# A change to a kernel

A Trainium2 kernel in raw Bass. Each change is traced through the code before it is run; then its result is given, and at the end why.

## The inputs

From the reference program:

~~~python
kernel_name = 'mk_flamingo_gated_d1_seqx_r4_4d35fd'
~~~

The reference program's inputs, by name, type and shape:

~~~text
x: float32 [16, 128, 512]
ctx_2048: float32 [16, 128, 512]
g_xattn: float32 [1]
g_ffn: float32 [1]
L0_ffn_w_router: float32 [512, 16]
L0_ffn_w_gate: float32 [16, 512, 256]
L0_ffn_w_up: float32 [16, 512, 256]
L0_ffn_w_down: float32 [16, 256, 512]
L0_ffn_w_sh_gate: float32 [512, 1408]
L0_ffn_w_sh_up: float32 [512, 1408]
L0_ffn_w_sh_down: float32 [1408, 512]
L0_ffn_w_sh_expert_gate: float32 [512, 1]
~~~

## The kernel

This version passes the check below. Parts that the changes do not touch are left out, as marked.

~~~python
from contextlib import ExitStack
import concourse.bass as bass
from concourse import mybir
F32 = mybir.dt.float32
F32R = mybir.dt.float32r
U32 = mybir.dt.uint32
I32 = mybir.dt.int32
ALU = mybir.AluOpType
ACT = mybir.ActivationFunctionType
AX_X = mybir.AxisListType.X
P = 128
class Group:
    def __init__(self, q, r):
        self.q, self.r, self.g = q, r, 4 * r + q
    def known(self):
        return isinstance(self.r, int)
    def at_least(self, n):
# ... lines 18 to 23 stand in the diff
        self.n, self.ex = n, ex
        self.order = n if n < self.BEFORE_EXPERTS else n + ex.NE
        self.j = self.order % 2
        self.tiles = 1 if n == 0 else ex.FE // P
        self.width = self.tiles * P
        self.at = 0 if n == 0 else (n - 1) * ex.FE + ex.HALF
    def unit(self, t):
        return 4 * self.n + t
    def tile(self, t, f):
        return t if self.tiles == 1 else 2 * self.unit(t) - 4 + f
    def slot(self, t, f):
# ... lines 35 to 37 left out
    def piece(self, tile, i):
        at = i * self.ex.PIECE
        return tile[:, at:at + (self.ex.KC * self.width if i < 2 else self.tiles * self.ex.D)]
class Experts:
    TERMS = ((0, 0), (1, 0), (0, 1))
    PIECE = 1024
    def __init__(self, sem, yn_t, ws, we, w_raw, w_split, g_ps, u_ps):
        self.NE, self.D, self.FE = we[0].shape
        self.FS = ws[0].shape[1]
        self.KC = self.D // P
# ... lines 48 to 57 left out
    def half(self, j, a):
        at = (2 * j + a) * 3 * self.PIECE
        return self.w_split[:, at:at + 3 * self.PIECE]
    def load_chunk(self, eng, c, landed):
        cols = slice(c.at, c.at + c.width)
        for i in range(2):
            eng.dma_start(c.piece(self.w_raw, i).rearrange("p (k f) -> p k f", k=self.KC),
# ... lines 65 to 67 left out
    def load_expert(self, eng, e, landed):
        both = self.w_raw[:, 0:2 * self.PIECE].rearrange("p (k c) -> p k c", k=self.KC)
# ... lines 70 to 74 left out
    def first_products(self, pe, c, t, f, piece):
        i = c.slot(t, f)
        dst, done = ((self.g_ps, self.g_done), (self.u_ps, self.u_done))[piece]
        n = 0
        for k in range(self.KC):
            for a, b in self.TERMS:
                w = c.piece(self.half(c.j, a), piece).rearrange("p (k f) -> p k f", k=self.KC)
                mm = pe.matmul(dst[i], w[:, k, f * P:(f + 1) * P], self.yn_t[:, b, k, t * self.SPAN:(t + 1) * self.SPAN],
                               start=(n == 0), stop=(n == 3 * self.KC - 1))
                n += 1
        mm.then_inc(done, 1)
def gated_block(nc, x, ctx_in, g_xattn, g_ffn, w_router, w_gate, w_up, w_down, ws_gate, ws_up, ws_down, w_eg, out):
    B, TOK, D = x.shape
    NE, _, FE = w_gate.shape
    FS = ws_gate.shape[1]
    HEADS = 8
    HD = TOK // HEADS
    HG = 4
    GR = HG * HD
    NG = B * HEADS // HG
    KC = D // P
    SCALE = float(HD) ** -0.5
    EPS = 1e-5
# ... lines 98 to 100 left out
    assert TOK == P and D == 512 and KC == 4 and HG * 32 == P and NG == 32 and FE == 256 and TOP == KC
    with ExitStack() as whole:
        def sem(name):
            return whole.enter_context(nc.semaphore(name))
        def held(stack, name, shape, dt=F32):
            return stack.enter_context(nc.sbuf_tensor(name, shape, dt))
        y_all = held(whole, "y_all", [P, B * D])
        yn_t = held(whole, "yn_t", [P, 2, KC, B * TOK], F32R)
        ident = held(whole, "ident", [P, P])
        w_r = held(whole, "w_r", [P, KC, 32])
        tanh_g = held(whole, "tanh_g", [P, 2])
# ... lines 112 to 117 left out
        w_raw = held(whole, "w_raw", [P, 3 * KC * FE])
        w_split = held(whole, "w_split", [P, 2 * 2 * 3 * KC * FE], F32R)
# ... lines 120 to 122 left out
        sb = lambda name, shape, dt=F32: held(attn, name, shape, dt)
        ps = lambda name, shape, dt=F32: attn.enter_context(nc.psum_tensor(name, shape, dt))
        q_stack = early_stacks[0::2] + late_stacks[0::2]
        k_stack = early_stacks[1::2] + late_stacks[1::2]
        probs = sb("probs", [P, 2, HG, D])
        v_rows = [sb(f"v_rows{i}", [GR, D]) for i in range(2)]
        v_t = [sb(f"v_t{i}", [P, KC, HG, 32]) for i in range(2)]
        maxima = [sb(f"maxima{i}", [P, 4 * HG]) for i in range(2)]
        max_parts = [sb(f"max_parts{i}", [P, 2, 2, 8]) for i in range(2)]
        max_t = sb("max_t", [8 * HG, P], F32R)
        o_sb = sb("o_sb", [P, D])
        recip = sb("recip", [P, KC, HG, 1])
        attn_t = sb("attn_t", [P, KC, TOK])
# ... lines 136 to 150 stand in the diff
                     w_raw=w_raw, w_split=w_split,
# ... lines 152 to 160 stand in the diff
        fixed_rows = [sem(f"fixed_rows{i}") for i in range(4)]
        x_loaded = [sem(f"x_loaded{i}") for i in range(2)]
# ... lines 163 to 169 stand in the diff
        v_loaded = [sem(f"v_loaded{i}") for i in range(2)]
        res_loaded = [sem(f"res_loaded{i}") for i in range(2)]
        y_kept = [sem(f"y_kept{i}") for i in range(2)]
        yn_stored = sem("yn_stored")
        pool_waited = sem("pool_waited")
        sa_done = sem("sa_done")
        max_done = sem("max_done")
        vm_done = sem("vm_done")
        mhi_done, mlo_done, mt_done, vt_done = sem("mhi_done"), sem("mlo_done"), sem("mt_done"), sem("vt_done")
        sb_done = sem("sb_done")
        exp_done = sem("exp_done")
# ... lines 181 to 188 stand in the diff
        def batch_late(s):
            return 2 * s.r - 1 if s.q == 1 else 2 * s.r
        def has_back(s):
            return s.q % 2 == 0 and s.at_least(2)
        def has_late(s):
            return s.q % 2 == 1 and s.at_least(3)
        def prepared(s):
            return s.q % 2 == 0 and s.before(NG - 4)
        def slots(eng, slot):
            for g in range(7):
                slot(Group(g % 4, g // 4))
            with eng.Fori(1, 6) as i:
                for q in (3, 4, 5, 6):
                    slot(Group(q % 4, i + q // 4))
            for g in range(27, NG):
# ... lines 204 to 209 stand in the diff
        @block.sync
        def _(sp):
            def load_rows(b, j, waits):
                if waits:
                    sp.wait_ge(xn_done, b - 1)
# ... lines 215 to 224 left out
            def load_values(j, b, half):
                sp.dma_start(v_rows[j][:, :], ctx_in[b][half * GR:(half + 1) * GR, :]).then_inc(v_loaded[j], 16)
            def load_stack(i, b, half, n):
                for stack, stored, dram in ((k_stack, k_stored, k_dram), (q_stack, q_stored, q_dram)):
                    sp.wait_ge(stored[half_of_pair(i)], 32 * n + 32)
                    for hf in range(2):
                        src = dram[b][half * HG + 2 * hf:half * HG + 2 * hf + 2].rearrange("h e m d -> (e m) h d")
                        sp.dma_start(stack[i][64 * hf:64 * hf + ROWS, :, :].bitcast(F32), src).then_inc(stack_loaded[i], 16)
            def half_of_pair(i):
                return i // 2
            def store_max_rows(i, g):
                sp.wait_ge(mt_done, g + 1)
                for hf in range(2):
                    sp.dma_start(q_stack[i][64 * hf + ROWS:64 * hf + ROWS + 2, :, :].bitcast(F32),
                                 max_t[16 * hf:16 * hf + 16, :].bitcast(F32)).then_inc(max_rows[i], 16)
            for b in range(2):
                load_rows(b, b, False)
            for b in range(2):
                store_halves(b, b)
                for half in range(2):
                    sp.wait_ge(fixed_rows[2 * b + half], 1)
                    load_stack(2 * b + half, b, half, 0)
# ... lines 247 to 251 left out
            def keep_y(b, j):
                sp.wait_ge(yn_done, b + 1)
                sp.dma_start(y_all[:, bass.ds(b * D, D)], x_res[j][:, :]).then_inc(y_kept[j], 16)
                sp.dma_start(yn_dram[b], yn[:, :]).then_inc(yn_stored, 16)
            def slot(s):
                if s.before(NG - 2):
                    sp.wait_ge(vm_done, s.g + 1)
                    load_values(s.q % 2, 2 * s.r + s.q // 2 + 1, s.q % 2)
                if s.q % 2 == 0:
                    b, j = 2 * s.r + s.q // 2, s.q // 2
                    if s.at_least(4):
                        keep_y(b - 2, j)
                        sp.wait_ge(y_kept[j], 16 * s.r)
                    sp.dma_start(x_res[j][:, :], x[b]).then_inc(res_loaded[j], 16)
                if s.before(NG - 1):
# ... lines 267 to 269 left out
                if s.q % 2 == 1 and s.before(NG - 5):
                    load_rows(2 * s.r + 3 + s.q // 2, (s.q // 2 + 1) % 2, True)
                if s.before(NG - 4):
                    sp.wait_ge(sb_done, 16 * s.g + 16)
                    load_stack(s.q, 2 * s.r + 2 + s.q // 2, s.q % 2, s.r + 1)
            slots(sp, slot)
            sp.wait_ge(sb_done, 16 * (NG - 2))
# ... lines 277 to 282 left out
        @block.gpsimd
        def _(pool):
            def lower_keys(b, j):
# ... lines 286 to 293 stand in the diff
                deviation(b, j)
                pool.tensor_copy(k_hi[j][:, :], k_in[j]).then_inc(k_hi_done, 1)
                pool.wait_ge(rstd_done, b + 1)
                lower_keys(b, j)
                pool.tensor_scalar(xn[j][:, :], x_in[j], mean_var[j][:, 0:1], rstd[j][:, 0:1],
                                   ALU.subtract, ALU.mult).then_inc(xn_done, 1)
                pool.wait_ge(xn_done, b + 1)
                pool.wait_ge(q_stored[j], 32 * n)
                pool.sem_inc(pool_waited, 1)
                pool.tensor_copy(q_hi[j][:, :], xn[j][:, :]).then_inc(q_hi_done, 1)
                lower_queries(b, j)
            def lower_queries(b, j):
# ... lines 306 to 323 stand in the diff
            lower_keys(1, 1)
# ... lines 325 to 332 stand in the diff
                    pool.wait_ge(ynt_done, b)
                    pool.wait_ge(yn_stored, 16 * b)
                pool.sem_inc(pool_waited, 1)
                pool.tensor_scalar(yn[:, :], x_res[j][:, :], mean_var2[:, 0:1], rstd2[:, 0:1],
                                   ALU.subtract, ALU.mult).then_inc(yn_done, 1)
            def split_yn(b):
                at = bass.ds(b * TOK, TOK)
                pool.wait_ge(yn32_done, b + 1)
                pool.sem_inc(pool_waited, 1)
                pool.tensor_copy(yn_t[:, 0, :, at], yn32[:, :, :]).then_inc(ynhi_done, 1)
# ... lines 343 to 360 stand in the diff
        @block.scalar
        def _(act):
            act.wait_ge(k_loaded[0], 16)
            act.activation(k_hi[0][:, :], k_in[0], ACT.Copy).then_inc(k_hi_done, 1)
            def upper_queries(b, j):
                act.wait_ge(xn_done, b + 1)
                act.activation(q_hi[j][:, :], xn[j][:, :], ACT.Copy).then_inc(q_hi_done, 1)
            upper_queries(0, 0)
# ... lines 369 to 375 stand in the diff
            act.dma_start(g_raw[:, 0:1], g_xattn.partition_broadcast(P)).then_inc(s_small, 16)
            act.dma_start(g_raw[:, 1:2], g_ffn.partition_broadcast(P)).then_inc(s_small, 16)
            act.wait_ge(s_small, 64)
            act.activation(tanh_g[:, :], g_raw[:, :], ACT.Tanh).then_inc(s_tanh, 1)
            def copy_out(g):
                act.wait_ge(pv_done, 4 * g + 4)
# ... lines 382 to 417 stand in the diff
                               ACT.Copy).then_inc(ex.w_hi_done, 1)
            act.wait_ge(ex.w_loaded, 48)
            for i in range(2):
# ... lines 421 to 426 stand in the diff
            def statistics(j, n):
                dve.wait_ge(x_loaded[j], 16 * n + 16)
# ... lines 429 to 436 stand in the diff
                first_variance(j, j)
                dve.wait_ge(rstd_done, j + 1)
                dve.tensor_scalar(xn[j][:, :], x_in[j], mean_var[j][:, 0:1], rstd[j][:, 0:1],
                                  ALU.subtract, ALU.mult).then_inc(xn_done, 1)
                dve.wait_ge(q_hi_done, j + 1)
                dve.tensor_tensor(q_lo[j][:, :], xn[j][:, :], q_hi[j][:, :].bitcast(F32), ALU.subtract).then_inc(q_lo_done, 1)
            dve.wait_ge(s_tanh, 1)
# ... lines 444 to 462 stand in the diff
                    dve.wait_ge(back_done, b)
                dve.wait_ge(rc_done, g + 1)
# ... lines 465 to 551 stand in the diff
                    pe.wait_ge(vt_done, g + 1)
                    if not (isinstance(g, int) and g == 0):
                        pe.wait_ge(o_done, g)
                pe.wait_ge(exp_done, 16 * g + 4 * c + 4)
                for j in range(HG):
# ... lines 557 to 633 stand in the diff
            slots(pe, slot)
            by_values(3, NG - 1, KC - 1)
            pe.wait_ge(ex.w_lo_done, 1)
# ... lines 637 to 651 stand in the diff
def experts(nc, whole, sem, ex, y_all, yn_dram, ident, w_r, tanh_g, out):
    B, TOK, D = out.shape
    NE, FE, KC, SPAN, NT, HALF = ex.NE, ex.FE, ex.KC, ex.SPAN, ex.NT, ex.HALF
# ... lines 655 to 661 left out
    BUFFER = 6 * ex.PIECE
    assert HALF == P and NSH == 5 and FE == 2 * P and NT == 4 and TT == 4 and TOK == P and B == NE
    stack = whole.enter_context(ExitStack())
    def held(at, name, shape, dt=F32):
        return at.enter_context(nc.sbuf_tensor(name, shape, dt))
    sb = lambda name, shape, dt=F32: held(stack, name, shape, dt)
    ps = lambda name, shape, dt=F32: stack.enter_context(nc.psum_tensor(name, shape, dt))
    w_raw, w_split, g_ps, u_ps = ex.w_raw, ex.w_split, ex.g_ps, ex.u_ps
    RING = 10
    with ExitStack() as place:
# ... lines 672 to 678 left out
        before = held(place, "before", [P, P])
# ... lines 680 to 683 left out
    with ExitStack() as place:
        stage = [held(place, f"stage{i}", [P, D]) for i in range(4)]
        x_split = [held(place, f"x_split{i}", [P, 2, KC, P], F32R) for i in range(2)]
# ... lines 687 to 710 left out
    d_ps = [ps(f"d_ps{i}", [P, D]) for i in range(4)]
# ... lines 712 to 714 left out
    s_const, s_route, s_routed, s_etop, s_thg = (sem(n) for n in ("s_fconst", "s_route", "s_routed", "s_etop", "s_thg"))
# ... lines 716 to 740 left out
    def tiles_in_turn(eng, one):
        for i in range(2):
            one(i, i)
# ... lines 744 to 754 left out
    def _(sp):
# ... lines 756 to 788 left out
        rows = out.rearrange("b p d -> p b d")
# ... lines 790 to 798 left out
    def _(pool):
        def split(order):
# ... lines 801 to 804 left out
            for i in range(3):
                raw = w_raw[:, i * ex.PIECE:(i + 1) * ex.PIECE]
                hi, lo = (ex.half(order % 2, a)[:, i * ex.PIECE:(i + 1) * ex.PIECE] for a in range(2))
                pool.tensor_copy(hi, raw).then_inc(w_hi_done, 1)
                pool.wait_ge(w_hi_done, 3 * order + i + 1)
                pool.tensor_tensor(lo, raw, hi.bitcast(F32), ALU.subtract).then_inc(w_lo_done, 1)
# ... lines 811 to 833 left out
        pool.iota(ids[:, :, :], pattern=[[1, NE], [0, B]], base=0, channel_multiplier=0,
                  allow_small_or_imprecise_dtypes=True).then_inc(s_const, 1)
        pool.iota(bound[:, :, :], pattern=[[0, NE], [P, 16]], base=0, channel_multiplier=0,
                  allow_small_or_imprecise_dtypes=True).then_inc(s_const, 1)
        pool.iota(number[:, :], pattern=[[0, 1]], base=0, channel_multiplier=1,
                  allow_small_or_imprecise_dtypes=True).then_inc(s_const, 1)
        pool.memset(ones[:, :], 1.0).then_inc(s_const, 1)
        pool.memset(restart[:, :], 1.0).then_inc(s_const, 1)
        pool.memset(sign[:, :], 1.0).then_inc(s_const, 1)
        pool.wait_ge(s_const, 6)
        pool.memset(restart[:, :].rearrange("p (e b) -> p e b", b=B)[:, :, 0:1], 0.0).then_inc(s_const, 1)
        pool.memset(sign[:, :].rearrange("p (e o) -> p e o", o=2)[:, :, 1:2], -1.0).then_inc(s_const, 1)
        pool.memset(bound[:, :, 0:1], -1.0).then_inc(s_const, 1)
        pool.affine_select(out=before[:, :], in_=ones[:, :], compare_op=ALU.is_gt, fill=0.0,
                           base=0, pattern=[[1, P]], channel_multiplier=-1).then_inc(s_const, 1)
# ... lines 849 to 868 left out
        for e in range(2, NE + 1):
# ... lines 870 to 872 left out
            pool.sem_inc(w_free, 1)
# ... lines 874 to 884 left out
    def _(act):
        def hidden(c):
            for t in range(NT):
                for f in range(c.tiles):
# ... lines 889 to 892 left out
                    act.activation(th[i][:, :], g_ps[i], ACT.Tanh, scale=0.5).then_inc(th_done, 1)
# ... lines 894 to 896 left out
                    act.activation(h_split[t % 2][:, 0, f, :], hid[i][:, :], ACT.Copy).then_inc(h_hi_done, 1)
# ... lines 898 to 931 left out
        pair = [None]
# ... lines 933 to 949 left out
    def _(dve):
        n_steps = [0]
        def step(ins):
# ... lines 953 to 1002 left out
        def positions():
            dve.wait_ge(rank_kept, 1)
            count = upto[:, :].rearrange("p (e b) -> p e b", b=B)[:, :, B - 1:B]
            tiles, end, start, rows = few
# ... lines 1007 to 1134 left out
    def _(pe):
# ... lines 1136 to 1145 left out
        def router():
            for n, (a, k) in enumerate((a, k) for a in range(2) for k in range(KC)):
                for t in range(NT):
                    mm = pe.matmul(d_ps[3][32 * t:32 * t + 32, :], w_r[:, k, :],
                                   ex.yn_t[:, a, k, t * SPAN:(t + 1) * SPAN].bitcast(F32), start=(n == 0), stop=(n == 2 * KC - 1))
            mm.then_inc(router_done, 1)
        def turn_logits():
# ... lines 1153 to 1155 left out
            for i in range(TT):
                mm = pe.transpose(g_ps[0][:, i * P:(i + 1) * P], logits_t[:, i * P:(i + 1) * P], ident[:, :])
# ... lines 1158 to 1163 left out
        def turn_row2():
            pe.wait_ge(row2_done, 1)
            pe.wait_ge(acc_done, 4 * shared[1].unit(3))
            for i in range(2):
                mm = pe.matmul(d_ps[3][0:1, i * P:(i + 1) * P], row2[:, i:i + 1], ident[:, :], start=True, stop=True)
            mm.then_inc(row2_turned, 1)
        def down(c, t):
# ... lines 1171 to 1174 left out
            for i in range(TT):
# ... lines 1176 to 1187 left out
                for f in range(c.tiles):
                    for a, b in ex.TERMS:
                        w = c.piece(ex.half(c.j, b), 2).rearrange("p (k d) -> p k d", d=D)
                        mm = pe.matmul(d_ps[i][:, :], h_split[t % 2][:, a, f, i * P:(i + 1) * P], w[:, f, :],
# ... lines 1192 to 1207 left out
        def turn_rows(i, j):
# ... lines 1209 to 1213 left out
            for k in range(KC):
                mm = pe.transpose(xt_ps[j][:, k * P:(k + 1) * P], x_rows[j][:, k * P:(k + 1) * P], ident[:, :])
            mm.then_inc(xt_done, 1)
        def weights_of(i):
            need = pe.value_load(tables[0:1, bass.ds(i, 1)], min_val=3 * FIRST + 3, max_val=3 * (FIRST + NE))
            at = pe.value_load(tables[0:1, bass.ds(i + P, 1)], min_val=0, max_val=BUFFER)
            return need, at
        def up(i, j, weights):
            need, at = weights
# ... lines 1223 to 1227 left out
            for k in range(KC):
                for a, b in ex.TERMS:
                    mm = pe.matmul(gu_ps[j], x_split[j][:, b, k, :], w_split[:, bass.ds(at + (a * 3 * ex.PIECE + k * 2 * FE), 2 * FE)],
# ... lines 1231 to 1233 left out
        def turn_hidden(i, j):
# ... lines 1235 to 1239 left out
            for f in range(2):
                mm = pe.transpose(ht_ps[j][:, f * P:(f + 1) * P], e_hid[j][:, f * P:(f + 1) * P], ident[:, :])
            mm.then_inc(ht_done, 1)
        def down_rows(i, j):
            at = pe.value_load(tables[0:1, bass.ds(i + P, 1)], min_val=0, max_val=BUFFER)
# ... lines 1245 to 1248 left out
            for f in range(2):
                for a, b in ex.TERMS:
                    mm = pe.matmul(o_ps[j][:, :], h_rows[j][:, a, f, :], w_split[:, bass.ds(at + (b * 3 * ex.PIECE + 2 * ex.PIECE + f * D), D)],
# ... lines 1252 to 1254 left out
        pair = [None]
# ... lines 1256 to 1306 left out
~~~

## The check

Each version is built for the chip and then run in the instruction-level simulator with its race detector on. The run must end, and the outputs must be finite and agree with the reference within bounds. A version can fail by a data race, a semaphore race, a deadlock, NaN or inf, wrong values, a read of memory that it has not written, or a refusal by the build. The simulator fills memory that was never written with NaN and refuses most reads of bytes that still belong to an earlier tile.

## Change 1, to the kernel above

~~~diff
--- before.py
+++ after.py
@@ -18,6 +18,8 @@
         return not self.known() or self.g >= n
     def before(self, n):
         return not self.known() or self.g < n
+    def earlier(self):
+        return Group((self.q - 1) % 4, self.r if self.q else self.r - 1)
 class Chunk:
     BEFORE_EXPERTS = 4
     def __init__(self, n, ex):
@@ -136,15 +138,13 @@
         x_res = [sb(f"x_res{i}", [P, D]) for i in range(2)]
         yn = sb("yn", [P, D])
         yn32 = sb("yn32", [P, KC, TOK])
-        expo = sb("expo", [P, 1])
         g_raw = sb("g_raw", [P, 2])
         bn = sb("bn", [P, 2, 6])
         mean_var = [sb(f"mean_var{i}", [P, 2]) for i in range(2)]
-        var_eps = [sb(f"var_eps{i}", [P, 1]) for i in range(2)]
+        back = sb("back", [P, D])
         rstd = [sb(f"rstd{i}", [P, 1]) for i in range(2)]
         bn2 = sb("bn2", [P, 6])
         mean_var2 = sb("mean_var2", [P, 2])
-        var_eps2 = sb("var_eps2", [P, 1])
         rstd2 = sb("rstd2", [P, 1])
         x_in, k_in = ([y_all[:, b * D:(b + 1) * D] for b in (B - n, B - n + 1)] for n in (2, 4))
         ex = Experts(sem, yn_t, (ws_gate, ws_up, ws_down), (w_gate, w_up, w_down),
@@ -152,9 +152,8 @@
                      g_ps=[score_ps[:, i, 0, :] for i in range(2)], u_ps=[score_ps[:, i, 1, :] for i in range(2)])
         first_chunk = Chunk(0, ex)
         sa_ps = score_ps
-        sb_ps = ps("sb_ps", [P, 2, D])
+        sb_ps = ps("sb_ps", [P, 3, D])
         o_ps = ps("o_ps", [P, D])
-        m_ps = ps("m_ps", [P, D])
         q_dram, k_dram = (nc.dram_tensor(f"{n}_dram", (B, HEADS, HD, 3, D), F32, kind="Internal").ap() for n in "qk")
         yn_dram = nc.dram_tensor("yn_dram", (B, TOK, D), F32, kind="Internal").ap()
         s_const, s_small, s_tanh = sem("s_const"), sem("s_small"), sem("s_tanh")
@@ -163,7 +162,7 @@
         k_loaded = [sem(f"k_loaded{i}") for i in range(2)]
         k_stored = [sem(f"k_stored{i}") for i in range(2)]
         q_stored = [sem(f"q_stored{i}") for i in range(2)]
-        bn_done, mv_done, ve_done, rstd_done, xn_done = (sem(n) for n in ("bn_done", "mv_done", "ve_done", "rstd_done", "xn_done"))
+        bn_done, mv_done, rstd_done, xn_done = (sem(n) for n in ("bn_done", "mv_done", "rstd_done", "xn_done"))
         q_hi_done, q_lo_done, k_hi_done, k_lo_done = (sem(n) for n in ("q_hi_done", "q_lo_done", "k_hi_done", "k_lo_done"))
         stack_loaded = [sem(f"stack_loaded{i}") for i in range(4)]
         max_rows = [sem(f"max_rows{i}") for i in range(4)]
@@ -181,8 +180,8 @@
         pv_done = sem("pv_done")
         o_done = sem("o_done")
         ot_done, rc_done, norm_done = sem("ot_done"), sem("rc_done"), sem("norm_done")
-        back_done, y_done = sem("back_done"), sem("y_done")
-        bn2_done, mv2_done, ve2_done, rstd2_done, yn_done = (sem(n) for n in ("bn2_done", "mv2_done", "ve2_done", "rstd2_done", "yn_done"))
+        back_done, scaled_done, y_done = sem("back_done"), sem("scaled_done"), sem("y_done")
+        bn2_done, mv2_done, rstd2_done, yn_done = (sem(n) for n in ("bn2_done", "mv2_done", "rstd2_done", "yn_done"))
         ynt_done, yn32_done, ynhi_done, ynlo_done = (sem(n) for n in ("ynt_done", "yn32_done", "ynhi_done", "ynlo_done"))
         def batch_back(s):
             return 2 * s.r - 1 if s.q == 0 else 2 * s.r
@@ -204,6 +203,24 @@
                 slot(Group(g % 4, g // 4))
         def fix_rows(eng, i):
             eng.memset(k_stack[i][:, :, :].bitcast(F32), -1.0).then_inc(fixed_rows[i], 1)
+        PLACE = {6: 0, 7: 1, 0: 2, 1: 3, 2: 5, 3: 6, 4: 7, 5: 8}
+        OUTPUTS, VALUES, LAST = 4, 8, 17
+        def pair_of_unit(q, u):
+            return (q - (1 if u >= 6 else 2) + PLACE[u]) % 2
+        def pair_of_outputs(s):
+            return (s.q + OUTPUTS) % 2
+        def bank_of_score(e):
+            return e % 3 if e < VALUES else (e + 1) % 3
+        def units_of(s):
+            one, two = ((s.q + n) % 4 for n in (1, 2))
+            found = []
+            if s.known() and s.g == 0:
+                found += [(1, 1, 0, u) for u in (4, 5)]
+            if s.before(NG - 1):
+                found += [(one, s.g + 1, s.r + (s.q + 1) // 4, u) for u in (6, 7)]
+            if s.before(NG - 2):
+                found += [(two, s.g + 2, s.r + (s.q + 2) // 4, u) for u in range(6)]
+            return found
         def head(j):
             return j % 2, j // 2, 2 * (j % 2) + j // 2
         block = attn.enter_context(nc.Block())
@@ -286,8 +303,9 @@
                 pool.wait_ge(k_hi_done, b + 1)
                 pool.tensor_tensor(k_lo[j][:, :], k_in[j], k_hi[j][:, :].bitcast(F32), ALU.subtract).then_inc(k_lo_done, 1)
             def deviation(b, j):
-                pool.wait_ge(ve_done, b + 1)
-                pool.tensor_tensor(rstd[j][:, :], var_eps[j][:, :], expo[:, :], ALU.pow).then_inc(rstd_done, 1)
+                pool.wait_ge(mv_done, b + 1)
+                pool.sem_inc(pool_waited, 1)
+                pool.tensor_scalar(rstd[j][:, :], mean_var[j][:, 1:2], EPS, -0.5, ALU.add, ALU.pow).then_inc(rstd_done, 1)
             def prepare(b, j, n):
                 pool.wait_ge(k_loaded[j], 16 * n + 16)
                 pool.wait_ge(k_stored[j], 32 * n)
@@ -306,18 +324,17 @@
                 pool.wait_ge(q_hi_done, b + 1)
                 pool.tensor_tensor(q_lo[j][:, :], xn[j][:, :], q_hi[j][:, :].bitcast(F32), ALU.subtract).then_inc(q_lo_done, 1)
             pool.memset(ident[:, :], 0.0).then_inc(s_const, 1)
-            pool.memset(expo[:, :], -0.5).then_inc(s_const, 1)
             pool.memset(w_r[:, :, :], 0.0).then_inc(s_const, 1)
             fix_rows(pool, 0)
             fix_rows(pool, 1)
-            pool.wait_ge(s_const, 3)
+            pool.wait_ge(s_const, 2)
             deviation(0, 0)
             lower_keys(0, 0)
             pool.affine_select(out=ident[:, :], in_=ident[:, :], compare_op=ALU.not_equal, fill=1.0,
                                base=0, pattern=[[-1, P]], channel_multiplier=1).then_inc(s_const, 1)
             for j in range(2):
                 pool.memset(v_t[j][:, :, :, :], 0.0).then_inc(s_const, 1)
-            pool.wait_ge(s_const, 6)
+            pool.wait_ge(s_const, 5)
             for j in range(2):
                 pool.memset(v_t[j][:, :, :, HD:HD + 1], 1.0).then_inc(s_const, 1)
             deviation(1, 1)
@@ -325,8 +342,9 @@
             fix_rows(pool, 2)
             fix_rows(pool, 3)
             def reciprocal_deviation(b):
-                pool.wait_ge(ve2_done, b + 1)
-                pool.tensor_tensor(rstd2[:, :], var_eps2[:, :], expo[:, :], ALU.pow).then_inc(rstd2_done, 1)
+                pool.wait_ge(mv2_done, b + 1)
+                pool.sem_inc(pool_waited, 1)
+                pool.tensor_scalar(rstd2[:, :], mean_var2[:, 1:2], EPS, -0.5, ALU.add, ALU.pow).then_inc(rstd2_done, 1)
             def normed(b, j):
                 pool.wait_ge(rstd2_done, b + 1)
                 if not (isinstance(b, int) and b == 0):
@@ -343,18 +361,41 @@
                 pool.wait_ge(ynhi_done, b + 1)
                 pool.tensor_tensor(yn_t[:, 1, :, at], yn32[:, :, :], yn_t[:, 0, :, at].bitcast(F32),
                                    ALU.subtract).then_inc(ynlo_done, 1)
+            def split_maxima(q, g):
+                whole_max = maxima[q % 2][:, :].rearrange("p (h u) -> p h u", u=8)
+                hi, lo = (max_parts[q % 2][:, :, a, :] for a in range(2))
+                pool.wait_ge(max_done, 8 * g + 8)
+                if not (isinstance(g, int) and g < 2):
+                    pool.wait_ge(vm_done, g - 1)
+                pool.sem_inc(pool_waited, 1)
+                pool.tensor_copy(hi.bitcast(F32R), whole_max).then_inc(mhi_done, 1)
+                pool.wait_ge(mhi_done, g + 1)
+                pool.tensor_tensor(lo, whole_max, hi, ALU.subtract).then_inc(mlo_done, 1)
+            def residual(b, j, n):
+                pool.wait_ge(scaled_done, b + 1)
+                pool.wait_ge(res_loaded[j], 16 * n + 16)
+                pool.tensor_tensor(x_res[j][:, :], back[:, :], x_res[j][:, :], ALU.add).then_inc(y_done, 1)
             def slot(s):
+                if has_late(s):
+                    residual(batch_late(s), 1 if s.q == 1 else 0, s.r - 1 if s.q == 1 else s.r)
+                if s.q % 2 == 0 and s.at_least(4):
+                    split_yn(2 * s.r + s.q // 2 - 2)
+                if s.before(NG - 1):
+                    split_maxima((s.q + 1) % 4, s.g + 1)
                 if prepared(s):
                     prepare(2 * s.r + 2 + s.q // 2, s.q // 2, s.r + 1)
                 if has_late(s):
                     reciprocal_deviation(batch_late(s))
                     normed(batch_late(s), 1 if s.q == 1 else 0)
-                    split_yn(batch_late(s))
+            split_maxima(0, 0)
+            slots(pool, slot)
+            split_yn(B - 2)
             slots(pool, slot)
             for i in range(3):
                 pool.wait_ge(ex.w_hi_done, i + 1)
                 pool.tensor_tensor(first_chunk.piece(ex.half(0, 1), i), first_chunk.piece(w_raw, i),
                                    first_chunk.piece(ex.half(0, 0), i).bitcast(F32), ALU.subtract).then_inc(ex.w_lo_done, 1)
+            residual(B - 1, 1, B // 2 - 1)
             reciprocal_deviation(B - 1)
             normed(B - 1, 1)
             split_yn(B - 1)
@@ -369,7 +410,7 @@
             act.wait_ge(k_loaded[1], 16)
             act.activation(k_hi[1][:, :], k_in[1], ACT.Copy).then_inc(k_hi_done, 1)
             upper_queries(1, 1)
-            act.wait_ge(s_const, 3)
+            act.wait_ge(s_const, 2)
             act.dma_start(w_r[:, :, 0:NE], w_router.rearrange("(k p) e -> p k e", p=P)).then_inc(s_small, 16)
             act.dma_start(w_r[:, :, NE:NCOL], w_eg.rearrange("(k p) e -> p k e", p=P),
                           allow_slow_non_contiguous=True).then_inc(s_small, 16)
@@ -382,36 +423,44 @@
                 if not (isinstance(g, int) and g == 0):
                     act.wait_ge(ot_done, g)
                 act.activation(o_sb[:, :], o_ps[:, :], ACT.Copy).then_inc(o_done, 1)
-            def values_and_maxima(q, g, n):
+            def values_and_maxima(q, g, n, bank):
                 act.wait_ge(vm_done, g + 1)
                 if not (isinstance(g, int) and g == 0):
                     act.wait_ge(max_rows[(q - 1) % 4], 32 * n + 32)
-                act.activation(max_t[:, :], m_ps[0:8 * HG, 256:384], ACT.Copy).then_inc(mt_done, 1)
+                act.activation(max_t[:, :], sb_ps[0:8 * HG, bank, 256:384], ACT.Copy).then_inc(mt_done, 1)
                 if not (isinstance(g, int) and g < 2):
                     act.wait_ge(pv_done, 4 * g - 4)
                 act.activation(v_t[q % 2][:, :, :, 0:HD],
-                               m_ps[:, 0:KC * GR].rearrange("p (k h e) -> p k h e", k=KC, h=HG), ACT.Copy).then_inc(vt_done, 1)
+                               sb_ps[:, bank, 0:KC * GR].rearrange("p (k h e) -> p k h e", k=KC, h=HG), ACT.Copy).then_inc(vt_done, 1)
             def copy_yn(b):
                 act.wait_ge(ynt_done, b + 1)
                 if not (isinstance(b, int) and b == 0):
                     act.wait_ge(ynlo_done, b)
-                act.activation(yn32[:, :, :].rearrange("p k t -> p (k t)"), m_ps[:, :], ACT.Copy).then_inc(yn32_done, 1)
+                act.activation(yn32[:, :, :].rearrange("p k t -> p (k t)"), sb_ps[:, LAST % 3, :], ACT.Copy).then_inc(yn32_done, 1)
+            def scale_back(b, bank):
+                act.wait_ge(back_done, b + 1)
+                if not (isinstance(b, int) and b == 0):
+                    act.wait_ge(y_done, b)
+                act.activation(back[:, :], sb_ps[:, bank, :], ACT.Copy, scale=tanh_g[:, 0:1]).then_inc(scaled_done, 1)
             def slot(s):
                 for c in range(KC):
-                    if c == 2 and has_late(s):
-                        copy_yn(batch_late(s))
-                    if c == 3 and s.before(NG - 1):
-                        values_and_maxima((s.q + 1) % 4, s.g + 1, s.r)
+                    if c == 2 and s.before(NG - 1):
+                        values_and_maxima((s.q + 1) % 4, s.g + 1, s.r, VALUES % 3)
                     for j in range(HG):
                         n = 16 * s.g + HG * c + j
                         act.wait_ge(sb_done, n + 1)
                         if j == 0 and (c >= 2 or s.at_least(1)):
                             act.wait_ge(pv_done, 4 * s.g + c - 1)
-                        act.activation(probs[:, c % 2, head(j)[2], :], sb_ps[:, j % 2, :], ACT.Exp, scale=SCALE).then_inc(exp_done, 1)
+                        act.activation(probs[:, c % 2, head(j)[2], :], sb_ps[:, bank_of_score(HG * c + j), :],
+                                       ACT.Exp, scale=SCALE).then_inc(exp_done, 1)
                     if c == 0 and s.at_least(1):
                         copy_out(s.g - 1)
-            act.wait_ge(s_const, 8)
-            values_and_maxima(0, 0, None)
+                if has_back(s):
+                    scale_back(batch_back(s), LAST % 3)
+                if has_late(s):
+                    copy_yn(batch_late(s))
+            act.wait_ge(s_const, 7)
+            values_and_maxima(0, 0, None, LAST % 3)
             slots(act, slot)
             def upper_weights(i):
                 act.activation(first_chunk.piece(ex.half(0, 0), i), first_chunk.piece(w_raw, i),
@@ -421,6 +470,7 @@
                 upper_weights(i)
             copy_out(NG - 1)
             upper_weights(2)
+            scale_back(B - 1, 1)
             copy_yn(B - 1)
         @block.vector
         def _(dve):
@@ -429,8 +479,6 @@
                 dve.bn_stats(bn[:, j, :], x_in[j]).then_inc(bn_done, 1)
             def first_variance(b, j):
                 dve.bn_aggr(mean_var[j][:, :], bn[:, j, :]).then_inc(mv_done, 1)
-                dve.wait_ge(mv_done, b + 1)
-                dve.tensor_scalar(var_eps[j][:, :], mean_var[j][:, 1:2], EPS, None, ALU.add).then_inc(ve_done, 1)
             for j in range(2):
                 statistics(j, 0)
                 dve.wait_ge(bn_done, j + 1)
@@ -444,19 +492,12 @@
             def unit(q, g, u):
                 n = 8 * g + u
                 dve.wait_ge(sa_done, n + 1)
-                dve.tensor_reduce(maxima[q % 2][:, :].rearrange("p (h u) -> p u h", u=8)[:, u, :], sa_ps[:, u % 2, :, :],
+                if u == 0 and not (isinstance(g, int) and g < 2):
+                    dve.wait_ge(mlo_done, g - 1)
+                dve.tensor_reduce(maxima[q % 2][:, :].rearrange("p (h u) -> p u h", u=8)[:, u, :], sa_ps[:, pair_of_unit(q, u), :, :],
                                   AX_X, ALU.max).then_inc(max_done, 1)
-            def split_maxima(q, g):
-                whole_max = maxima[q % 2][:, :].rearrange("p (h u) -> p h u", u=8)
-                hi, lo = (max_parts[q % 2][:, :, a, :] for a in range(2))
-                dve.wait_ge(max_done, 8 * g + 8)
-                if not (isinstance(g, int) and g < 2):
-                    dve.wait_ge(vm_done, g - 1)
-                dve.tensor_copy(hi.bitcast(F32R), whole_max).then_inc(mhi_done, 1)
-                dve.wait_ge(mhi_done, g + 1)
-                dve.tensor_tensor(lo, whole_max, hi, ALU.subtract).then_inc(mlo_done, 1)
-            def normalise(q, g, b):
-                view = m_ps[:, :].rearrange("p (k h e) -> p k h e", k=KC, h=HG)
+            def normalise(q, g, b, bank):
+                view = bank.rearrange("p (k h e) -> p k h e", k=KC, h=HG)
                 dve.wait_ge(ot_done, g + 1)
                 dve.reciprocal(recip[:, :, :, :], view[:, :, :, HD:HD + 1]).then_inc(rc_done, 1)
                 if q % 2 == 0 and not (isinstance(g, int) and g == 0):
@@ -465,87 +506,95 @@
                 dst = attn_t[:, :, (q % 2) * GR:(q % 2 + 1) * GR].rearrange("p k (h e) -> p k h e", h=HG)
                 dve.tensor_tensor(dst, view[:, :, :, 0:HD], recip[:, :, :, :].to_broadcast([P, KC, HG, HD]),
                                   ALU.mult).then_inc(norm_done, 1)
-            def residual(b, j, n):
-                dve.wait_ge(back_done, b + 1)
-                if not (isinstance(b, int) and b == 0):
-                    dve.wait_ge(yn_done, b)
-                dve.wait_ge(res_loaded[j], 16 * n + 16)
-                dve.scalar_tensor_tensor(out=x_res[j][:, :], in0=m_ps[:, :], scalar=tanh_g[:, 0:1], in1=x_res[j][:, :],
-                                         op0=ALU.mult, op1=ALU.add).then_inc(y_done, 1)
+            def last_statistics(b, j):
                 dve.wait_ge(y_done, b + 1)
                 dve.bn_stats(bn2[:, :], x_res[j][:, :]).then_inc(bn2_done, 1)
-            def variance(b):
+            def last_variance(b):
                 dve.bn_aggr(mean_var2[:, :], bn2[:, :]).then_inc(mv2_done, 1)
-                dve.wait_ge(mv2_done, b + 1)
-                dve.tensor_scalar(var_eps2[:, :], mean_var2[:, 1:2], EPS, None, ALU.add).then_inc(ve2_done, 1)
             def batch_of_previous(s):
                 return 2 * s.r + (s.q + 1) // 2 - 1
             def slot(s):
                 q, g = s.q, s.g
                 q1, q2 = (q + 1) % 4, (q + 2) % 4
-                if has_late(s):
-                    residual(batch_late(s), 1 if q == 1 else 0, s.r - 1 if q == 1 else s.r)
-                    dve.wait_ge(bn2_done, batch_late(s) + 1)
+                if s.known() and g == 0:
+                    unit(1, 1, 4)
+                    unit(1, 1, 5)
+                if s.before(NG - 1):
+                    unit(q1, g + 1, 6)
+                    unit(q1, g + 1, 7)
                 if prepared(s):
                     statistics(q // 2, s.r + 1)
                     dve.wait_ge(bn_done, 2 * s.r + q // 2 + 3)
-                if s.before(NG - 1):
-                    unit(q1, g + 1, 4)
+                if has_late(s):
+                    last_statistics(batch_late(s), 1 if q == 1 else 0)
+                    dve.wait_ge(bn2_done, batch_late(s) + 1)
+                if s.before(NG - 2):
+                    unit(q2, g + 2, 0)
                 if prepared(s):
                     first_variance(2 * s.r + q // 2 + 2, q // 2)
                 if has_late(s):
-                    variance(batch_late(s))
-                if s.before(NG - 1):
-                    unit(q1, g + 1, 5)
-                if has_late(s):
-                    normalise((q - 1) % 4, g - 1, batch_of_previous(s))
-                if s.before(NG - 1):
-                    unit(q1, g + 1, 6)
-                if s.at_least(1) and not has_late(s):
-                    normalise((q - 1) % 4, g - 1, batch_of_previous(s))
-                if s.before(NG - 1):
-                    unit(q1, g + 1, 7)
-                    split_maxima(q1, g + 1)
-                if s.before(NG - 2):
-                    unit(q2, g + 2, 0)
+                    last_variance(batch_late(s))
                 if s.before(NG - 2):
                     unit(q2, g + 2, 1)
-                    unit(q2, g + 2, 2)
+                if s.at_least(1):
+                    normalise((q - 1) % 4, g - 1, batch_of_previous(s), sa_ps[:, pair_of_outputs(s), 0, :])
                 if s.before(NG - 2):
-                    unit(q2, g + 2, 3)
+                    for u in range(2, 6):
+                        unit(q2, g + 2, u)
             for u in range(8):
                 unit(0, 0, u)
-            split_maxima(0, 0)
             for u in range(4):
                 unit(1, 1, u)
             slots(dve, slot)
-            normalise(3, NG - 1, B - 1)
-            residual(B - 1, 1, B // 2 - 1)
+            normalise(3, NG - 1, B - 1, sb_ps[:, 0, :])
+            last_statistics(B - 1, 1)
             dve.wait_ge(bn2_done, B)
-            variance(B - 1)
+            last_variance(B - 1)
         @block.tensor
         def _(pe):
-            pe.wait_ge(s_const, 8)
+            pe.wait_ge(s_const, 7)
             def scores(i, g, r, u, n_th):
-                n, hf = 8 * g + u, 1 - n_th
+                n, hf, pair = 8 * g + u, 1 - n_th, pair_of_unit(i, u)
                 if u == 0 and n_th == 0:
                     pe.wait_ge(stack_loaded[i], 64 * r + 64)
-                if n_th == 0 and not (isinstance(n, int) and n < 2):
-                    pe.wait_ge(max_done, n - 1)
+                if n_th == 0:
+                    if isinstance(g, int) and g < 2:
+                        if n >= 2:
+                            pe.wait_ge(max_done, n - 1)
+                    elif u == 2:
+                        pe.wait_ge(max_done, n)
+                    elif u == 3:
+                        pe.wait_ge(max_done, n - 1)
+                        pe.wait_ge(norm_done, g - 2)
+                    else:
+                        pe.wait_ge(max_done, n - 1)
                 rows, at = slice(64 * hf, 64 * hf + ROWS), (u % 4) * P
-                mm = pe.matmul(sa_ps[:, u % 2, hf, :], q_stack[i][rows, u // 4, at:at + P],
+                mm = pe.matmul(sa_ps[:, pair, hf, :], q_stack[i][rows, u // 4, at:at + P],
                                k_stack[i][rows, u // 4, :], start=True, stop=True)
                 if n_th == 1:
                     mm.then_inc(sa_done, 1)
             def scores_t(s, c, j):
-                n = 16 * s.g + HG * c + j
-                if c == 0 and j == 0:
+                e = HG * c + j
+                n = 16 * s.g + e
+                if e == 0:
                     pe.wait_ge(max_rows[s.q], 32 * s.r + 32)
-                if not (isinstance(n, int) and n < 2):
+                if e == 2:
+                    if has_back(s.earlier()):
+                        pe.wait_ge(scaled_done, batch_back(s.earlier()) + 1)
+                    elif has_late(s.earlier()):
+                        pe.wait_ge(yn32_done, batch_late(s.earlier()) + 1)
+                    elif s.known() and s.g == 0:
+                        pe.wait_ge(vt_done, 1)
+                elif e == VALUES + 2:
+                    if s.before(NG - 1):
+                        pe.wait_ge(vt_done, s.g + 2)
+                elif e in (VALUES, VALUES + 1):
                     pe.wait_ge(exp_done, n - 1)
+                elif e >= 3 or s.at_least(1):
+                    pe.wait_ge(exp_done, n - 1 if e < 2 else n - 2)
                 hf, p, _ = head(j)
                 rows = slice(64 * hf, 64 * hf + ROWS + 2)
-                pe.matmul(sb_ps[:, j % 2, :], k_stack[s.q][rows, p, c * P:(c + 1) * P],
+                pe.matmul(sb_ps[:, bank_of_score(e), :], k_stack[s.q][rows, p, c * P:(c + 1) * P],
                           q_stack[s.q][rows, p, :], start=True, stop=True).then_inc(sb_done, 1)
             def by_values(q, g, c):
                 if c == 0:
@@ -557,77 +606,68 @@
                     mm = pe.matmul(o_ps[32 * j:32 * j + 32, :], v_t[q % 2][:, c, j, :], probs[:, c % 2, j, :],
                                    start=(c == 0), stop=(c == KC - 1))
                 mm.then_inc(pv_done, 1)
-            def values_and_maxima(q, g, b):
+            def values_and_maxima(q, g, b, bank):
                 pe.wait_ge(v_loaded[q % 2], 16 * b + 16)
                 pe.wait_ge(mlo_done, g + 1)
-                pe.transpose(m_ps[0:8 * HG, 256:384], max_parts[q % 2][:, :, :, :].rearrange("p h a u -> p (h a u)"), ident[:, :])
+                pe.transpose(sb_ps[0:8 * HG, bank, 256:384], max_parts[q % 2][:, :, :, :].rearrange("p h a u -> p (h a u)"), ident[:, :])
                 for c in range(KC):
-                    mm = pe.transpose(m_ps[:, c * GR:(c + 1) * GR], v_rows[q % 2][:, c * P:(c + 1) * P], ident[0:GR, 0:GR])
+                    mm = pe.transpose(sb_ps[:, bank, c * GR:(c + 1) * GR], v_rows[q % 2][:, c * P:(c + 1) * P], ident[0:GR, 0:GR])
                 mm.then_inc(vm_done, 1)
-            def outputs_t(g):
+            def outputs_t(g, bank):
                 pe.wait_ge(o_done, g + 1)
                 for c in range(KC):
-                    mm = pe.transpose(m_ps[:, c * P:(c + 1) * P], o_sb[:, c * P:(c + 1) * P], ident[:, :])
+                    mm = pe.transpose(bank[:, c * P:(c + 1) * P], o_sb[:, c * P:(c + 1) * P], ident[:, :])
                 mm.then_inc(ot_done, 1)
-            def back(b):
+            def turn_back(b, bank):
                 pe.wait_ge(norm_done, 2 * b + 2)
                 for c in range(KC):
-                    mm = pe.transpose(m_ps[:, c * P:(c + 1) * P], attn_t[:, c, :], ident[:, :])
+                    mm = pe.transpose(sb_ps[:, bank, c * P:(c + 1) * P], attn_t[:, c, :], ident[:, :])
                 mm.then_inc(back_done, 1)
             def normed_t(b):
                 pe.wait_ge(yn_done, b + 1)
                 for c in range(KC):
-                    mm = pe.transpose(m_ps[:, c * P:(c + 1) * P], yn[:, c * P:(c + 1) * P], ident[:, :])
+                    mm = pe.transpose(sb_ps[:, LAST % 3, c * P:(c + 1) * P], yn[:, c * P:(c + 1) * P], ident[:, :])
                 mm.then_inc(ynt_done, 1)
-            ORDER = (("TSTSTSTSV", "TSTSOTSTSV", "TSTSMTSTSV", "TSTSBTSTSV"),
-                     ("TSTSSSTTV", "TSTSOTSTSVN", "TSTSMTSTSV", "TSTSSSTTV"))
+            ORDER = ("TSTSTSTSV", "TSTSTSTSOV", "MTSTSTSTSV", "TSTSTSTSVL")
+            FIRST_ORDER = ("TSSTSSTSSTSSV",) + ORDER[1:]
             def slot(s):
-                q, g, r = s.q, s.g, s.r
-                q1, q2 = (q + 1) % 4, (q + 2) % 4
+                q, g = s.q, s.g
+                halves = [(unit, n_th) for unit in units_of(s) for n_th in range(2)]
                 for c in range(KC):
-                    j = n = 0
-                    for step in ORDER[q % 2][c]:
+                    j = 0
+                    for step in (FIRST_ORDER if s.known() and g == 0 else ORDER)[c]:
                         if step == "T":
                             scores_t(s, c, j)
                             j += 1
-                        elif step == "S":
-                            u, half = 2 * c + n // 2 + (4 if c < 2 else -4), n % 2
-                            n += 1
-                            if c < 2 and s.before(NG - 1):
-                                scores(q1, g + 1, r + (q + 1) // 4, u, half)
-                            if c >= 2 and s.before(NG - 2):
-                                scores(q2, g + 2, r + (q + 2) // 4, u, half)
+                        elif step == "S" and halves:
+                            unit, n_th = halves.pop(0)
+                            scores(*unit, n_th)
                         elif step == "V" and c > 0:
                             by_values(q, g, c - 1)
                         elif step == "V" and s.at_least(1):
                             by_values((q - 1) % 4, g - 1, KC - 1)
                         elif step == "O" and s.at_least(1):
-                            if q % 2 == 1 and s.at_least(3):
-                                pe.wait_ge(y_done, 2 * r + q // 2)
+                            if s.before(NG - 2):
+                                pe.wait_ge(max_done, 8 * g + 17)
                             else:
-                                pe.wait_ge(vt_done, g + 1)
-                            outputs_t(g - 1)
-                        elif step == "N" and has_late(s):
-                            pe.wait_ge(norm_done, g)
-                            normed_t(batch_late(s))
+                                pe.wait_ge(max_done, 8 * NG - 1 if g == NG - 2 else 8 * NG)
+                            outputs_t(g - 1, sa_ps[:, pair_of_outputs(s), 0, :])
                         elif step == "M" and s.before(NG - 1):
+                            pe.wait_ge(exp_done, 16 * g + VALUES - 2)
+                            values_and_maxima((q + 1) % 4, g + 1, 2 * s.r + (q + 1) // 2, VALUES % 3)
+                        elif step == "L" and (has_back(s) or has_late(s)):
+                            pe.wait_ge(exp_done, 16 * g + 14)
+                            if has_back(s):
+                                turn_back(batch_back(s), LAST % 3)
                             if has_late(s):
-                                pe.wait_ge(yn32_done, batch_late(s) + 1)
-                            elif s.at_least(1):
-                                pe.wait_ge(norm_done, g)
-                            else:
-                                pe.wait_ge(vt_done, 1)
-                            values_and_maxima(q1, g + 1, 2 * r + (q + 1) // 2)
-                        elif step == "B" and has_back(s):
-                            pe.wait_ge(vt_done, g + 2)
-                            back(batch_back(s))
+                                normed_t(batch_late(s))
             for u in range(8):
                 for half in range(2):
                     scores(0, 0, 0, u, half)
             for u in range(2):
                 for half in range(2):
                     scores(1, 1, 0, u, half)
-            values_and_maxima(0, 0, 0)
+            values_and_maxima(0, 0, 0, LAST % 3)
             for u in range(2, 4):
                 for half in range(2):
                     scores(1, 1, 0, u, half)
@@ -637,15 +677,13 @@
             pe.wait_ge(ynlo_done, 8)
             pe.wait_ge(max_done, 8 * NG)
             ex.first_products(pe, first_chunk, 0, 0, 0)
-            pe.wait_ge(yn32_done, B - 1)
-            outputs_t(NG - 1)
+            outputs_t(NG - 1, sb_ps[:, 0, :])
             pe.wait_ge(ex.w_lo_done, 2)
             ex.first_products(pe, first_chunk, 0, 0, 1)
-            pe.wait_ge(norm_done, NG)
-            back(B - 1)
+            turn_back(B - 1, 1)
             for piece in range(2):
                 ex.first_products(pe, first_chunk, 1, 0, piece)
-            pe.wait_ge(y_done, B)
+            pe.wait_ge(yn32_done, B - 1)
             normed_t(B - 1)
         attn.close()
         experts(nc, whole, sem, ex, y_all, yn_dram, ident, w_r, tanh_g, out)
~~~

### Trace

1. The hunks, in order.
- `earlier()` gives the preceding Group.
- `expo`, `var_eps`, `var_eps2` go; `back` [P, D] comes.
- `m_ps` goes; `sb_ps` becomes [P, 3, D].
- `ve_done` and `ve2_done` go, `scaled_done` comes.
- Helpers `PLACE`, `pair_of_unit`, `bank_of_score`, `units_of` are added.
- Pool: `deviation` and `reciprocal_deviation` use add then pow; `s_const` counts drop by one; `split_maxima` and `residual` move to Pool; `split_yn` moves one slot later; the lines after `def slot` change.
- Scalar: copies read banks of `sb_ps`; `scale_back` is new.
- Vector: `normalise` takes a bank; units are reordered.
- Tensor: new ORDER, waits and banks.

2. Sizes. NG = B*8/4 = 32 gives B = 16. `score_ps` is used with two pairs of two banks, so four banks; `sb_ps` takes three and `o_ps` one. Eight banks is the PSUM total. `back` adds 2 KiB per partition in SBUF, which is small growth, and the full total cannot be formed from the printed lines.

3. `s_const`. Pool now increments: ident and w_r give 2, affine_select 3, two v_t memsets 5, two ones-memsets 7. The waits are 2, 5 and 7 on Pool, Scalar and Tensor. They match.

4. Does the first pass of the slots hang around batch 0? In slot 2 Tensor reaches "L" and runs `turn_back(0)`, which needs `norm_done` 2. Vector's slot 2 runs `normalise` for g = 1, fed by `outputs_t(1)` at Tensor's c = 1 of slot 2. Scalar ends slot 2 with `scale_back(0)`. Pool's slot 3 starts `residual(0)` on `scaled_done` 1, and Vector waits `y_done` 1 only after units 6 and 7 of group 4. Pool's `split_maxima(0, 4)` needs `max_done` 40, which those units supply. `normed(0)` then meets Tensor's `normed_t(0)` at the end of slot 3. No cycle.

5. A middle slot, 5. `batch_late` is 1. `residual(1)` needs `scaled_done` 2, from Scalar's end of slot 4. Pool's slot 4 holds `split_yn(0)` (needs `yn32_done` 1 from Scalar's slot 3), `split_maxima` for g = 5 (`max_done` 48, Vector's slot 4 units 6 and 7) and `prepare(4, 0, 2)`. All are supplied by earlier or parallel work.

6. The pair shared by outputs and scores: `outputs_t(g-1)` waits `max_done` 8g + 17, meaning unit 0 of group g+2 was reduced. PLACE[0] = 2, so that unit's pair is (q+2-2+2)%2 = q%2, the same as `pair_of_outputs` = (q+4)%2. Unit 3 of group g+2 (PLACE 6) is on that pair and waits `norm_done` for g, incremented by `normalise` of g-1. Unit 2 (PLACE 5) lies on the other pair, where unit 1 was, and waits `max_done, n`. Ordered.

7. The removed `yn_done` wait in `residual`: who protects `mean_var2` from `last_variance(b)` while Pool's `normed(b-1)` reads it? Tensor's `normed_t(b-1)` waits `yn_done` b before the later `turn_back(b)`, then `back_done`, `scaled_done`, `y_done` and Vector. That chain closes it.

8. Now the tail of Pool's program. The added lines include `split_maxima(0, 0)`, `slots(pool, slot)`, `split_yn(B - 2)`, and the context line `slots(pool, slot)` remains after these three. The `-` lines above remove only the inner `split_yn(batch_late(s))`. So Pool runs all 32 slots twice. Every other printed engine calls `slots` once.

9. Does anything block the second pass? Its waits name absolute values. Slot 0 asks `max_done` 16, long since passed at 256; `vm_done` is not asked for g < 2; later `k_loaded`, `q_stored`, `scaled_done` and `res_loaded` ask for values reached in the first pass. Nothing holds it and nothing orders it.

10. The first instructions of the second pass: slot 0 calls `split_maxima(1, 1)`. `tensor_copy(hi...)` writes `max_parts[1]`, then `wait_ge(mhi_done, 2)`. `mhi_done` already stands at 32, so the wait passes before this copy has completed. `tensor_tensor(lo, whole_max, hi)` then reads `hi` with no live wait behind the write. The Trainium skill's page on synchronisation of the GPSIMD cores says completion of a Pool instruction does not hold back the next one. Each core does serve its own partitions here, so silicon might return the right bytes; a check on ordering still has no edge. Is this the only conflict?

11. No, cross-engine ones follow. Second-pass `prepare(2, 0, 1)` reads `k_in[0]`, which is batch 13's part of `y_all`; SP's `keep_y(13, ...)` writes those bytes by DMA, and Pool's wait `k_loaded[0]` 32 is stale. Second-pass `residual(0)` in slot 3 reads `back` and writes `x_res` behind `scaled_done` 1. Second-pass `split_yn(0)` in slot 4 rewrites `yn_t[:, 0, :, 0:128]` from a stale `yn32`.

12. Semaphores are spoiled as well. Vector's `wait_ge(y_done, B)` for batch 15 and Tensor's `yn_done` 16 can be met by second-pass increments, and `x_res` gets `back` added again. Those come after slot 0's unordered pair. No hang arises from waits of the ge kind with surplus increments.

13. The first pass shows no fault in the places traced. The fault met first is the unordered write and read of `max_parts` in the repeated slot 0, certain on every schedule, followed by the conflicts on `y_all`. Semaphore races and wrong values would rank after that. The forecast is a data race.

Verdict before the run: it fails with a data race (chance of passing: 3 in 100).

### Result

The version was refused by the build.

~~~text
AssertionError: tensor_scalar on nc.gpsimd: op0=add and op1=pow must each be one of bypass, add, subtract, mult, max, min, is_equal, is_gt, is_ge, is_le, is_lt, the Pool engine's TENSOR_SCALAR op set (neuron-cc: NCC_IXCG966 "Instruction engine check failed (Pool)"; a bit-vector op pair is a Vector-engine-only form there, NCC_IBIR766). not_equal and the bit-vector ops run on nc.vector.tensor_scalar; divide, pow, mod and abs_max on neither engine's tensor_scalar
  line 1342, in kernel: gated_block(nc, *args)
  line 300, in gated_block: @block.gpsimd
  line 331, in _: deviation(0, 0)
  line 308, in deviation: pool.tensor_scalar(rstd[j][:, :], mean_var[j][:, 1:2], EPS, -0.5, ALU.add, ALU.pow).then_inc(rstd_done, 1)
~~~

## Trying a fix

The message refuses `pool.tensor_scalar` with op0=add and op1=pow. Line 331 calls `deviation(0, 0)`, and line 308 holds the added add-and-pow line; `reciprocal_deviation` has the same slip. The earlier Pool `tensor_tensor` pow was accepted. Pool must therefore add EPS, wait for that result, then use `tensor_tensor` with `expo`; this keeps the work off Vector. `expo` returns as one more `s_const` increment, giving counts 3, 6 and 8. Two further faults need mending. The second `slots(pool, slot)` repeats 32 slots, as steps 8 to 12 found. In `scores`, groups 0 and 1 let unit 2 wait for `max_done` n - 1 only, although PLACE 3 and 5 put units 1 and 2 on one pair; unit 1 must be reduced first, which needs n.

~~~diff
--- before.py
+++ after.py
@@ -139,4 +139,7 @@
         yn = sb("yn", [P, D])
         yn32 = sb("yn32", [P, KC, TOK])
+        expo = sb("expo", [P, 1])
+        var_eps = [sb(f"var_eps{i}", [P, 1]) for i in range(2)]
+        var_eps2 = sb("var_eps2", [P, 1])
         g_raw = sb("g_raw", [P, 2])
         bn = sb("bn", [P, 2, 6])
@@ -182,4 +185,5 @@
         ot_done, rc_done, norm_done = sem("ot_done"), sem("rc_done"), sem("norm_done")
         back_done, scaled_done, y_done = sem("back_done"), sem("scaled_done"), sem("y_done")
+        ve_done, ve2_done = sem("ve_done"), sem("ve2_done")
         bn2_done, mv2_done, rstd2_done, yn_done = (sem(n) for n in ("bn2_done", "mv2_done", "rstd2_done", "yn_done"))
         ynt_done, yn32_done, ynhi_done, ynlo_done = (sem(n) for n in ("ynt_done", "yn32_done", "ynhi_done", "ynlo_done"))
@@ -306,5 +310,7 @@
                 pool.wait_ge(mv_done, b + 1)
                 pool.sem_inc(pool_waited, 1)
-                pool.tensor_scalar(rstd[j][:, :], mean_var[j][:, 1:2], EPS, -0.5, ALU.add, ALU.pow).then_inc(rstd_done, 1)
+                pool.tensor_scalar(var_eps[j][:, :], mean_var[j][:, 1:2], EPS, None, ALU.add).then_inc(ve_done, 1)
+                pool.wait_ge(ve_done, b + 1)
+                pool.tensor_tensor(rstd[j][:, :], var_eps[j][:, :], expo[:, :], ALU.pow).then_inc(rstd_done, 1)
             def prepare(b, j, n):
                 pool.wait_ge(k_loaded[j], 16 * n + 16)
@@ -325,8 +331,9 @@
                 pool.tensor_tensor(q_lo[j][:, :], xn[j][:, :], q_hi[j][:, :].bitcast(F32), ALU.subtract).then_inc(q_lo_done, 1)
             pool.memset(ident[:, :], 0.0).then_inc(s_const, 1)
+            pool.memset(expo[:, :], -0.5).then_inc(s_const, 1)
             pool.memset(w_r[:, :, :], 0.0).then_inc(s_const, 1)
             fix_rows(pool, 0)
             fix_rows(pool, 1)
-            pool.wait_ge(s_const, 2)
+            pool.wait_ge(s_const, 3)
             deviation(0, 0)
             lower_keys(0, 0)
@@ -335,5 +342,5 @@
             for j in range(2):
                 pool.memset(v_t[j][:, :, :, :], 0.0).then_inc(s_const, 1)
-            pool.wait_ge(s_const, 5)
+            pool.wait_ge(s_const, 6)
             for j in range(2):
                 pool.memset(v_t[j][:, :, :, HD:HD + 1], 1.0).then_inc(s_const, 1)
@@ -345,5 +352,7 @@
                 pool.wait_ge(mv2_done, b + 1)
                 pool.sem_inc(pool_waited, 1)
-                pool.tensor_scalar(rstd2[:, :], mean_var2[:, 1:2], EPS, -0.5, ALU.add, ALU.pow).then_inc(rstd2_done, 1)
+                pool.tensor_scalar(var_eps2[:, :], mean_var2[:, 1:2], EPS, None, ALU.add).then_inc(ve2_done, 1)
+                pool.wait_ge(ve2_done, b + 1)
+                pool.tensor_tensor(rstd2[:, :], var_eps2[:, :], expo[:, :], ALU.pow).then_inc(rstd2_done, 1)
             def normed(b, j):
                 pool.wait_ge(rstd2_done, b + 1)
@@ -391,5 +400,4 @@
             slots(pool, slot)
             split_yn(B - 2)
-            slots(pool, slot)
             for i in range(3):
                 pool.wait_ge(ex.w_hi_done, i + 1)
@@ -411,5 +419,5 @@
             act.activation(k_hi[1][:, :], k_in[1], ACT.Copy).then_inc(k_hi_done, 1)
             upper_queries(1, 1)
-            act.wait_ge(s_const, 2)
+            act.wait_ge(s_const, 3)
             act.dma_start(w_r[:, :, 0:NE], w_router.rearrange("(k p) e -> p k e", p=P)).then_inc(s_small, 16)
             act.dma_start(w_r[:, :, NE:NCOL], w_eg.rearrange("(k p) e -> p k e", p=P),
@@ -460,5 +468,5 @@
                 if has_late(s):
                     copy_yn(batch_late(s))
-            act.wait_ge(s_const, 7)
+            act.wait_ge(s_const, 8)
             values_and_maxima(0, 0, None, LAST % 3)
             slots(act, slot)
@@ -553,5 +561,5 @@
         @block.tensor
         def _(pe):
-            pe.wait_ge(s_const, 7)
+            pe.wait_ge(s_const, 8)
             def scores(i, g, r, u, n_th):
                 n, hf, pair = 8 * g + u, 1 - n_th, pair_of_unit(i, u)
@@ -561,5 +569,5 @@
                     if isinstance(g, int) and g < 2:
                         if n >= 2:
-                            pe.wait_ge(max_done, n - 1)
+                            pe.wait_ge(max_done, n if u == 2 else n - 1)
                     elif u == 2:
                         pe.wait_ge(max_done, n)
~~~

Both deviations now use Pool forms within the message's list or already used before, with a wait between the add and the power. The constant counts match three, six and eight increments. Pool runs its slots once, and early unit 2 waits for unit 1, which Vector can always reduce. The risks are one more semaphore than the starting kernel, the SBUF total with `back`, and a hidden ordering fault in the large reordering. Chance of passing: 66 in 100.

The patched version failed with a data race.

~~~text
RaceCondition: Single-core race (core 0)
WRITE(recip) without proper synchronization with prior op READ(recip) which is DVE instruction #384, but this WRITE is only synchronized with DVE instructions through #383.
Prior Instruction I-2568 : DVE TensorTensor wait:S[rc_done]>=31 out=[dt.float32@attn_t_set:[[512, 128], [128, 4], [1, 64]]] in=[dt.float32@score_ps_set+1024:[[2048, 128], [32, 16], [1, 16]], dt.float32@recip_set:[[16, 128], [1, 16], [0, 16]]] op=AluOpType.mult  update:S[norm_done]++1
Current Instruction I-2570 : DVE Reciprocal wait:S[ot_done]>=32 out=[dt.float32@recip_set:[[16, 128], [1, 16]]] in=[dt.float32@sb_ps_set+16:[[1536, 128], [32, 16]]]  update:S[rc_done]++1
~~~

### A second try, on top of the first

The first try's cause held: the refusal is gone and the run reaches Vector's last `normalise`, where a fault hidden by it shows. Instruction #384 is the `tensor_tensor` of `normalise` for g = 30: it waits `rc_done` 31 and reads `recip`. The next `reciprocal`, for g = 31, waits only `ot_done` 32 and writes `recip`. Tensor sends that count from the tail's `outputs_t(NG - 1, sb_ps[:, 0, :])`, which waits `o_done` 32 and `max_done` 256. Neither covers `norm_done` 31. The change set this off by deleting the tail's `pe.wait_ge(yn32_done, B - 1)` and moving the outputs to `sb_ps`, which no longer needs the old reader gone. The repair must make `norm_done` 31 precede the write; a Vector wait beside it delays no Tensor work.

~~~diff
--- before.py
+++ after.py
@@ -555,4 +555,5 @@
                 unit(1, 1, u)
             slots(dve, slot)
+            dve.wait_ge(norm_done, NG - 1)
             normalise(3, NG - 1, B - 1, sb_ps[:, 0, :])
             last_statistics(B - 1, 1)
~~~

The wait covers the read of `recip` for g = 30, and `norm_done` 32 is incremented only after it, so neither a deadlock nor a semaphore race follows. Inside the slots the run found every earlier pair ordered. The rest of the tail is ordered by `norm_done`, `y_done` and `yn32_done` as read. What remains open is the use of `score_ps` by the first products and the left-out expert lines. Chance of passing: 80 in 100.

The patched version passed the check.

The last run confirms the mended power, the single Pool pass and the tail order together; no hunk was run alone, and the patched version was not run on a chip. It cures the faults for the check. It gives up the fused add and power, restoring `expo`, `var_eps`, `var_eps2`, `ve_done` and `ve2_done`. Second cause corrected: the deleted tail wait is not decisive. In slot 31, step "N" had `pe.wait_ge(norm_done, g)`; its loss removed that order.

## Why change 1 failed

The rule for the refusal is the message's: both ops of a Pool `tensor_scalar` must come from its list, which leaves out `pow`. Before the change Vector added `EPS`, and Pool raised to the power with `tensor_tensor` and `expo`, the form the patched version takes up again.

The rule for the race, as the check applies it: a scratch tile such as `recip`, read by one compute instruction and overwritten by a later compute instruction that does not read it, may be rewritten only once a wait or an explicit drain, direct or carried through other engines, covers its last read, on the same engine too. The Trainium skill's Vector engine page warns that the flush between two operations does not make a same-engine read after write safe. The pair here is a write after a read, and it was not run on a chip.

Before the change Tensor kept this order. Step "N" of slot 31 waited `norm_done` 31 before the tail's `outputs_t(NG - 1)`, so `ot_done` 32 carried it to Vector. The new step "L" waits `exp_done` and `yn_done` instead. Restoring only the tail's `yn32_done` wait would not bring the order back, since the new `normed_t(14)` is not ordered after `norm_done` 31.

On a chip. The build refuses this version, so no program exists and nothing reaches a chip.

The trace in hindsight. No step tested whether the new instruction's ops are legal on Pool. Step 1 recorded "add then pow" and step 3 went on to `s_const`. The old detour through `expo` and `tensor_tensor` was the printed hint. Step 13 is false in naming the pair on `max_parts` as the fault met first, since a build refusal comes before any race.

Steps 8 to 12 found a real second fault, the doubled `slots(pool, slot)`. The patched version removes it; its race was not run. In step 11 `k_in[0]` is batch 12's part of `y_all`, since B - 4 = 12. `keep_y(13, ...)` writes the bytes of `k_in[1]`, so the pair named there does not overlap.

Step 6 checked the pairs only for groups from 2 on. In group 0 units 1 and 2 both fall on pair 1, and in group 1 both fall on pair 0. The wait for `max_done` n - 1 before unit 2 covers unit 0 but not unit 1, so unit 1's scores may be overwritten before their reduce. The patched version waits n there; this fault was not run alone.

The trace followed the tail of Pool's program but not those of Tensor and Vector. Listing what each removed Tensor wait had carried would have shown that the last `reciprocal` had lost its order after the previous read of `recip`. The second run met that fault.

To carry over. When a change fuses two operations into one `tensor_scalar` on Pool, check each op against that engine's set before tracing any order. An op that was legal in `tensor_tensor` there, such as `pow`, need not be legal in the scalar form. When a change removes waits, list what each one carried to other engines, and check the last use of every scratch tile after the loop as well.
